# Double-buffering of the message tile in the edge-aggregation loop, with DVE steps reordered and the input-norm statistics moved into the new half

A Trainium2 kernel in raw Bass, reviewed for correctness before it was run.

## The reference

~~~python
import numpy as np
import jax
import jax.numpy as jnp
def _softmax(x, axis=-1):
    return jax.nn.softmax(x, axis=axis)
def _gelu(x):
    return jax.nn.gelu(x, approximate=True)
def _silu(x):
    return jax.nn.silu(x)
def _sigmoid(x):
    return jax.nn.sigmoid(x)
def _layernorm(x, axis=-1, eps=1e-05):
    m = jnp.mean(x, axis=axis, keepdims=True)
    v = jnp.var(x, axis=axis, keepdims=True)
    return (x - m) / jnp.sqrt(v + eps)
def _scatter_add(tgt, idx, src, axis=0):
    return tgt.at[idx].add(src)
def _segment_sum(src, seg, n):
    return jax.ops.segment_sum(src, seg, n)
kernel_name = 'mk_gps_d1_gnn_r8_ee1035'
def setup_inputs(seed: int=0):
    np.random.seed(seed)
    _w = jnp.asarray
    def _rec_inputs():
        import jax
        import jax.numpy as jnp
        _gk = jax.random.key(seed)
        x = -0.0003713 + 1 * jax.random.normal(jax.random.fold_in(_gk, 1), (6250, 256), jnp.float32)
        src = jax.random.randint(jax.random.fold_in(_gk, 2), (200000,), 0, 6250, jnp.int32)
        dst = jnp.minimum((6250 * jax.random.uniform(jax.random.fold_in(_gk, 3), (200000,)) ** 2.0).astype(jnp.int32), 49999)
        _o = jnp.argsort(dst, stable=True)
        src = src[_o]
        dst = dst[_o]
        return (x, src, dst)
    x, src, dst = _rec_inputs()
    def _L0_gnn_setup():
        import jax, jax.numpy as jnp
        import numpy as np
        N_NODES = 6250
        N_EDGES = 100000
        FEATURES = 256
        HEADS = 8
        HEAD_DIM = FEATURES // HEADS
        LAYERS = 3
        NEG_SLOPE_ATTN = 0.2
        NEG_SLOPE_ACT = 0.01
        def _gat_layer(x, W, al, ar, b, src, dst, apply_act):
            h = (x @ W).reshape(N_NODES, HEADS, HEAD_DIM)
            el = jnp.einsum('nhd,hd->nh', h, al)
            er = jnp.einsum('nhd,hd->nh', h, ar)
            e = jax.nn.leaky_relu(el[src] + er[dst], negative_slope=NEG_SLOPE_ATTN)
            m = jax.ops.segment_max(e, dst, num_segments=N_NODES)
            ex = jnp.exp(e - m[dst])
            s = jax.ops.segment_sum(ex, dst, num_segments=N_NODES)
            a = ex / s[dst]
            msg = h[src] * a[:, :, None]
            out = jax.ops.segment_sum(msg, dst, num_segments=N_NODES)
            out = out + b.reshape(1, HEADS, HEAD_DIM)
            out = out.reshape(N_NODES, FEATURES)
            if apply_act:
                out = jax.nn.leaky_relu(out, negative_slope=NEG_SLOPE_ACT)
            return out
        key = jax.random.key(seed)
        ks = jax.random.split(key, 7)
        x = jax.random.normal(ks[0], (N_NODES, FEATURES), dtype=jnp.float32)
        src = jax.random.randint(ks[1], (N_EDGES,), 0, N_NODES, dtype=jnp.int32)
        dst = jax.random.randint(ks[2], (N_EDGES,), 0, N_NODES, dtype=jnp.int32)
        W = jax.random.normal(ks[3], (LAYERS, FEATURES, FEATURES), dtype=jnp.float32) / np.sqrt(FEATURES)
        al = jax.random.normal(ks[4], (LAYERS, HEADS, HEAD_DIM), dtype=jnp.float32) * 0.1
        ar = jax.random.normal(ks[5], (LAYERS, HEADS, HEAD_DIM), dtype=jnp.float32) * 0.1
        b = jnp.zeros((LAYERS, FEATURES), dtype=jnp.float32)
        return {'x': x, 'src': src, 'dst': dst, 'W': W, 'al': al, 'ar': ar, 'b': b}
    _L0_gnn_all = _L0_gnn_setup()
    _L0_gnn_in = {k: v for k, v in _L0_gnn_all.items() if k in ('W', 'al', 'ar', 'b')}
    del _L0_gnn_all
    def _L0_mix_setup():
        import jax, jax.numpy as jnp
        import numpy as np
        NUM_HEADS = 8
        key = jax.random.key(seed)
        ks = jax.random.split(key, 5)
        B, N, C = (8, 2048, 256)
        x = jax.random.normal(ks[0], (B, N, C), dtype=jnp.float32)
        Wq = jax.random.normal(ks[1], (C, C), dtype=jnp.float32) * 0.02
        Wkv = jax.random.normal(ks[2], (2 * C, C), dtype=jnp.float32) * 0.02
        Wproj = jax.random.normal(ks[3], (C, C), dtype=jnp.float32) * 0.02
        bproj = jnp.zeros((C,), dtype=jnp.float32)
        return {'x': x, 'Wq': Wq, 'Wkv': Wkv, 'Wproj': Wproj, 'bproj': bproj}
    _L0_mix_all = _L0_mix_setup()
    _L0_mix_in = {k: v for k, v in _L0_mix_all.items() if k in ('Wq', 'Wkv', 'Wproj', 'bproj')}
    del _L0_mix_all
    def _L0_ffn_setup():
        import jax, jax.numpy as jnp
        import numpy as np
        E = 8
        K = 2
        D = 256
        H = 512
        DOUT = 256
        EPS = 1e-05
        key = jax.random.key(seed)
        ks = jax.random.split(key, 9)
        s = 0.02
        return {'x': jax.random.normal(ks[0], (4, 1024, D), jnp.float32), 'gamma': 1.0 + 0.05 * jax.random.normal(ks[1], (D,), jnp.float32), 'beta': 0.05 * jax.random.normal(ks[2], (D,), jnp.float32), 'Wr': 0.01 * jax.random.normal(ks[3], (D, E), jnp.float32), 'br': jnp.zeros((E,), jnp.float32), 'W1': s * jax.random.normal(ks[4], (E, D, H), jnp.float32), 'b1': s * jax.random.normal(ks[5], (E, H), jnp.float32), 'W2': s * jax.random.normal(ks[6], (E, H, DOUT), jnp.float32), 'b2': s * jax.random.normal(ks[7], (E, DOUT), jnp.float32)}
    _L0_ffn_all = _L0_ffn_setup()
    _L0_ffn_in = {k: v for k, v in _L0_ffn_all.items() if k in ('gamma', 'beta', 'Wr', 'br', 'W1', 'b1', 'W2', 'b2')}
    del _L0_ffn_all
    return {'x': x, 'src': src, 'dst': dst, 'L0_gnn_W': _L0_gnn_in['W'], 'L0_gnn_al': _L0_gnn_in['al'], 'L0_gnn_ar': _L0_gnn_in['ar'], 'L0_gnn_b': _L0_gnn_in['b'], 'L0_mix_Wq': _L0_mix_in['Wq'], 'L0_mix_Wkv': _L0_mix_in['Wkv'], 'L0_mix_Wproj': _L0_mix_in['Wproj'], 'L0_mix_bproj': _L0_mix_in['bproj'], 'L0_ffn_gamma': _L0_ffn_in['gamma'], 'L0_ffn_beta': _L0_ffn_in['beta'], 'L0_ffn_Wr': _L0_ffn_in['Wr'], 'L0_ffn_br': _L0_ffn_in['br'], 'L0_ffn_W1': _L0_ffn_in['W1'], 'L0_ffn_b1': _L0_ffn_in['b1'], 'L0_ffn_W2': _L0_ffn_in['W2'], 'L0_ffn_b2': _L0_ffn_in['b2']}
def reference(x, src, dst, L0_gnn_W, L0_gnn_al, L0_gnn_ar, L0_gnn_b, L0_mix_Wq, L0_mix_Wkv, L0_mix_Wproj, L0_mix_bproj, L0_ffn_gamma, L0_ffn_beta, L0_ffn_Wr, L0_ffn_br, L0_ffn_W1, L0_ffn_b1, L0_ffn_W2, L0_ffn_b2):
    import jax
    import jax.numpy as jnp
    def _L0_gnn_ref(x, src, dst, W, al, ar, b):
        import jax, jax.numpy as jnp
        import numpy as np
        N_NODES = 6250
        N_EDGES = 100000
        FEATURES = 256
        HEADS = 8
        HEAD_DIM = FEATURES // HEADS
        LAYERS = 3
        NEG_SLOPE_ATTN = 0.2
        NEG_SLOPE_ACT = 0.01
        def _gat_layer(x, W, al, ar, b, src, dst, apply_act):
            h = (x @ W).reshape(N_NODES, HEADS, HEAD_DIM)
            el = jnp.einsum('nhd,hd->nh', h, al)
            er = jnp.einsum('nhd,hd->nh', h, ar)
            e = jax.nn.leaky_relu(el[src] + er[dst], negative_slope=NEG_SLOPE_ATTN)
            m = jax.ops.segment_max(e, dst, num_segments=N_NODES)
            ex = jnp.exp(e - m[dst])
            s = jax.ops.segment_sum(ex, dst, num_segments=N_NODES)
            a = ex / s[dst]
            msg = h[src] * a[:, :, None]
            out = jax.ops.segment_sum(msg, dst, num_segments=N_NODES)
            out = out + b.reshape(1, HEADS, HEAD_DIM)
            out = out.reshape(N_NODES, FEATURES)
            if apply_act:
                out = jax.nn.leaky_relu(out, negative_slope=NEG_SLOPE_ACT)
            return out
        for i in range(LAYERS):
            x = _gat_layer(x, W[i], al[i], ar[i], b[i], src, dst, apply_act=i + 1 < LAYERS)
        return x
    def _L0_mix_ref(x, Wq, Wkv, Wproj, bproj):
        import jax, jax.numpy as jnp
        import numpy as np
        NUM_HEADS = 8
        B, N, C = x.shape
        h = NUM_HEADS
        d = C // h
        q = jnp.einsum('bnc,oc->bno', x, Wq).reshape(B, N, h, d).transpose(0, 2, 1, 3)
        kv = jnp.einsum('bnc,oc->bno', x, Wkv).reshape(B, N, 2, h, d)
        k = kv[:, :, 0].transpose(0, 2, 1, 3)
        v = kv[:, :, 1].transpose(0, 2, 1, 3)
        q = jax.nn.elu(q) + 1.0
        k = jax.nn.elu(k) + 1.0
        k_sum = k.sum(axis=2)
        D_inv = 1.0 / jnp.maximum(jnp.einsum('bhnd,bhd->bhn', q, k_sum), 1e-06)
        context = jnp.einsum('bhnd,bhne->bhde', k, v)
        attn = jnp.einsum('bhnd,bhde->bhne', q, context) * D_inv[..., None]
        out = attn.transpose(0, 2, 1, 3).reshape(B, N, C)
        out = jnp.einsum('bnc,oc->bno', out, Wproj) + bproj
        return out
    def _L0_ffn_ref(x, gamma, beta, Wr, br, W1, b1, W2, b2):
        import jax, jax.numpy as jnp
        import numpy as np
        E = 8
        K = 2
        D = 256
        H = 512
        DOUT = 256
        EPS = 1e-05
        mu = jnp.mean(x, axis=-1, keepdims=True)
        var = jnp.mean(jnp.square(x - mu), axis=-1, keepdims=True)
        xn = (x - mu) * jax.lax.rsqrt(var + EPS) * gamma + beta
        logits = jnp.einsum('bsd,de->bse', xn, Wr) + br
        top_vals, top_idx = jax.lax.top_k(logits, K)
        w = jax.nn.softmax(top_vals, axis=-1)
        w_full = jnp.einsum('bsk,bske->bse', w, jax.nn.one_hot(top_idx, E, dtype=w.dtype))
        y = jnp.zeros(x.shape[:-1] + (DOUT,), x.dtype)
        for e in range(E):
            h = jax.nn.gelu(jnp.einsum('bsd,dh->bsh', xn, W1[e]) + b1[e], approximate=False)
            y_e = jnp.einsum('bsh,hd->bsd', h, W2[e]) + b2[e]
            y = y + y_e * w_full[..., e, None]
        return y
    xn = _layernorm(x, axis=-1)
    x = x + _L0_gnn_ref(xn, src, dst, L0_gnn_W, L0_gnn_al, L0_gnn_ar, L0_gnn_b) + _L0_mix_ref(xn[None], L0_mix_Wq, L0_mix_Wkv, L0_mix_Wproj, L0_mix_bproj)[0]
    x = x + _L0_ffn_ref(_layernorm(x, axis=-1)[None], L0_ffn_gamma, L0_ffn_beta, L0_ffn_Wr, L0_ffn_br, L0_ffn_W1, L0_ffn_b1, L0_ffn_W2, L0_ffn_b2)[0]
    return x
_drawn_inputs = setup_inputs
def setup_inputs(seed=0):
    import zlib
    import numpy as np
    out = dict(_drawn_inputs(seed))
    spreads = {'L0_gnn_b': (0.0, 0.1), 'L0_mix_bproj': (0.0, 0.1), 'L0_ffn_br': (0.0, 0.1)}
    factors = {'L0_gnn_ar': 8.0,
     'L0_mix_Wq': 8.0,
     'L0_mix_Wkv': 8.0,
     'L0_mix_Wproj': 8.0,
     'L0_ffn_gamma': 6.063,
     'L0_ffn_beta': 4.857,
     'L0_ffn_b1': 8.0,
     'L0_ffn_b2': 4.323}
    for name, (base, spread) in spreads.items():
        noise = np.random.default_rng([zlib.crc32(name.encode()), seed]).standard_normal(out[name].shape)
        drawn = base * np.exp(spread * noise) if base else spread * noise
        out[name] = jnp.asarray(drawn.astype(out[name].dtype))
    for name, factor in factors.items():
        out[name] = (out[name] * factor).astype(out[name].dtype)
    return out
~~~

## The kernel before

This version passed the check below.

Parts that the change does not touch are left out, as marked.

~~~python
import numpy as np
import concourse.bass as bass
from concourse import mybir
from contextlib import ExitStack
F32 = mybir.dt.float32
BF16 = mybir.dt.bfloat16
I32 = mybir.dt.int32
U32 = mybir.dt.uint32
U16 = mybir.dt.uint16
ALU = mybir.AluOpType
ACT = mybir.ActivationFunctionType
AX = mybir.AxisListType
P = 128
N = 6250
E = 200000
C = 256
H = 8
D = C // H
LAYERS = 3
NT = -(-N // P)
NP = NT * P
CH = 4
SLOT = CH * P
RING = 4
LISTS = 2 * RING
LEAST = 5
BATCH = 4
CHUNK = 8
CTL = 10
THIRD = 21846
CELL = 64
SHIFT = (SLOT // CELL).bit_length() - 1
CELLS = 32
EP = CELLS * CELL * P
NO_NODE = 65535
BIG = 4096
EXT = C + 3 * H
MSG = H * (D + 1)
ROW = MSG + 2 * H
UV = 2 * H
SLOTS_MAX = EP // SLOT + LISTS
TOTAL_MAX = NT * SLOTS_MAX
PARTS = 3
EXPERTS = 8
HID = 512
HB = HID // P
SLOPE = 0.2
LEAK = 0.01
EPS = 1e-5
R_LOGIT, R_MAX, R_INDEX, R_D, R_T, R_W12, R_W = 0, 8, 16, 24, 28, 32, 40
SAFE = 60.0
LOW = -1e30
K_ID, K_IOTA, K_BASE, K_VALID, K_CELL, K_CINV, K_TRI, K_LAST, K_MASK, K_ONE, K_NODE = (
# ... lines 54 to 56 left out
K_PREV = K_NODE + NT + 1
K_NEXT = K_PREV + NT
K_ALL = K_NEXT + NT
# ... lines 60 to 77 left out
def build(nc, a, out):
    es = ExitStack()
    with es:
        def sb(name, shape, dt=F32):
            return es.enter_context(nc.sbuf_tensor(name, shape, dt))
        def sem(name):
            return es.enter_context(nc.semaphore(name))
        table = [nc.dram_tensor(f"table{l}", (NP, ROW), F32).ap() for l in range(LAYERS)]
        xnT_d = nc.dram_tensor("xnT_d", (NT, P, C), F32).ap()
        qT_d = nc.dram_tensor("qT_d", (NT, P, C), F32).ap()
        ctl_d = nc.dram_tensor("ctl_d", (NT, CTL), I32).ap()
        dst16_d = nc.dram_tensor("dst16_d", (EP,), U16).ap()
        row_lists = nc.dram_tensor("row_lists", ((TOTAL_MAX + 2 * CHUNK) * SLOT * 2,), I32).ap()
        dst_lists = nc.dram_tensor("dst_lists", ((TOTAL_MAX + 2 * CHUNK) * SLOT,), U16).ap()
# ... lines 92 to 107 left out
        wr = sb("wr", [P, 2, EXPERTS])
        gb = sb("gb", [P, 4])
        br = sb("br", [P, EXPERTS])
        eler = sb("eler", [P, NT, 3 * H])
        uvb = sb("uvb", [P, NT + 1, PARTS, UV], BF16)
        meta = sb("meta", [P, LISTS, CH, 2], I32)
        dstb = sb("dstb", [P, LISTS, SLOT], U16)
        iota_t = sb("iota_t", [P, P])
        gat = sb("gat", [P, RING, CH, ROW])
        dl = sb("dl", [P, CH])
        sel = sb("sel", [P, CH, P])
        selT = sb("selT", [P, SLOT], BF16)
        lg2 = sb("lg2", [P, CH, UV])
        lg = sb("lg", [P, CH, H])
        ex = sb("ex", [P, CH, H])
        msg = sb("msg", [P, CH, MSG])
        zb = sb("zb", [P, MSG], BF16)
        ctl = sb("ctl", [1, NT, CTL], I32)
        small = sb("small", [P, 256])
        ismall = sb("ismall", [P, 64], I32)
        mv = sb("mv", [P, NT, 2])
        bst = sb("bst", [P, 7, 6])
        bag = sb("bag", [P, 7, 2])
        rstd = sb("rstd", [P, NT])
        deviate = sb("deviate", [P, 1])[:]
        warm = sb("warm", [P, 2])
        xn = sb("xn", [P, 2, C])
        xT = sb("xT", [P, 2, 2, P])
        hrow = sb("hrow", [P, 2, ROW])
        rec = sb("rec", [P, H])
        region = sb("region", [P, 3584])
        dcell = region[:, 0:CELLS * CELL].bitcast(I32).rearrange("p (a b) -> p a b", b=CELL)
        albc = region[:, 2048:2048 + LAYERS * C].rearrange("p (l c) -> p l c", c=C)
        arbc = region[:, 2816:2816 + LAYERS * C].rearrange("p (l c) -> p l c", c=C)
        d16 = msg[:, :, :].rearrange("p c m -> p (c m)")[:, 0:EP // P // 2].bitcast(U16)
        hit = gat[:, :, :, :].rearrange("p a b c -> p (a b c)")
        xnTs = region[:, 0:256].rearrange("p (b n) -> p b n", b=2)
        span_flag = ismall[0:1, 8:9]
        seg = msg[:, :, :].rearrange("p c m -> p (c m)")[:, 0:H * P].rearrange("p (h n) -> p h n", h=H)
        uv = region[:, 256:256 + NT * UV].rearrange("p (t w) -> p t w", w=UV)
        neg = region[:, 256:768]
        epos = region[:, 768:1280]
        kq = region[:, 1280:1792]
        vx = region[:, 1792:1792 + C + 1]
        ctxm = region[:, 2060:2316].rearrange("p (b n) -> p b n", b=2)
        ksx = region[:, 2316:2572].rearrange("p (b n) -> p b n", b=2)
        qTs = region[:, 2572:2828].rearrange("p (b n) -> p b n", b=2)
        den = region[:, 2828:3084]
        ats = region[:, 3084:3340]
        gT = region[:, 0:1024].rearrange("p (s b n) -> p s b n", s=2, b=HB)
        yacc = region[:, 1024:1536].rearrange("p (s c) -> p s c", s=2)
        rt = region[:, 1536:1600]
        wT = region[0:EXPERTS, 1700:1828]
        mi8 = region[:, 1830:1838].bitcast(U32)
        def by_head(x):
            return x.rearrange("p (h d) -> p h d", h=H)
        bank = [es.enter_context(nc.psum_tensor(f"bank{i}", [P, 512], F32)) for i in range(8)]
        acc = bank[0]
        uv_p = bank[2]
        y_psum = (bank[1], bank[7])
        q_psum = bank[1][:, 0:C]
        tp = hp = bank[3]
        ex_p = bank[4][:, 0:CH * H].rearrange("p (c h) -> p c h", h=H)
        first_tp, first_hp = (tp, bank[2]), (bank[4], bank[5])
        bias_p = y_psum[1][:, C:2 * C]
        x_in, k_in, w_in, d_in, late_in = map(sem, ("x_in", "k_in", "w_in", "d_in", "late_in"))
        ext_ready, var_ready, std_ready, flags_ready, flagsT_ready, slots_ready, sums_ready, ctl_ready = map(
            sem, ("ext_ready", "var_ready", "std_ready", "flags_ready", "flagsT_ready", "slots_ready", "sums_ready",
                  "ctl_ready"))
        ctl_out, ctl_in, zeros_ready = sem("ctl_out"), sem("ctl_in"), sem("zeros_ready")
# ... lines 178 to 205 left out
        ROWS = [[16 * (NT // 2 + 2), 16 * (NT // 2 + 1)]] + [[16 * (NT + 1), 0]] * (LAYERS - 1)
        LATE = 12
        AHEAD = LISTS
# ... lines 209 to 228 left out
        def _(sp):
# ... lines 230 to 232 left out
            for l in range(LAYERS):
                sp.dma_start(wext[:, l, :, 0:C], a["W"][l].rearrange("(k p) c -> p k c", p=P)).then_inc(w_in, 16)
            sp.dma_start(albc, a["al"].rearrange("(a l) c -> a l c", a=1).to_broadcast([P, LAYERS, C])).then_inc(w_in, 16)
            sp.dma_start(arbc, a["ar"].rearrange("(a l) c -> a l c", a=1).to_broadcast([P, LAYERS, C])).then_inc(w_in, 16)
            for dst, src in ((b_bc[:], a["b"].rearrange("(a l) c -> a l c", a=1).to_broadcast([P, LAYERS, C])),
                             (bproj[:], a["bproj"].rearrange("(a c) -> a c", a=1).to_broadcast([P, C])),
# ... lines 239 to 247 left out
            sp.wait_ge(d16_ready, 1)
            sp.dma_start(dst16_d.rearrange("(p e) -> p e", p=P), d16).then_inc(d16_out, 16)
            sp.wait_ge(ctl_ready, 1)
            sp.dma_start(ctl_d, ismall[0:NT, 16:16 + CTL]).then_inc(ctl_out, 16)
# ... lines 252 to 294 left out
            for l in range(LAYERS):
                def edges_of(g, start, first):
                    return nc.s_assert_within(start + (g - first) * SLOT, 0, EP - SLOT,
                                              skip_runtime_bounds_check_because="a tile's slots end inside the padding")
                with sp.If(exact_asked(sp, l) > 0), sp.Fori(0, NT) as T:
                    _, start, _, last, shift, first = tile_loads(sp, T)
                    with sp.Fori(first, last + 1) as g:
                        sp.wait_ge(seg_free[l], g + shift)
                        sp.sem_inc(seg_taken, 1)
                        sp.dma_start(meta[:, 0, :, :].rearrange("p c w -> p (c w)"),
                                     a["edges"][bass.ds(2 * edges_of(g, start, first), SLOT * 2)].rearrange("(p f) -> p f", p=P)
                                     ).then_inc(seg_meta[l], 16)
                def load_batch(b):
# ... lines 308 to 311 left out
                    sp.dma_start(dstb[:, bass.ds(half, BATCH), :].rearrange("p s e -> p (s e)"),
                                 dst_lists[bass.ds(b * (BATCH * SLOT), BATCH * SLOT)].rearrange("(a e) -> a e", a=1).to_broadcast([P, BATCH * SLOT])
                                 ).then_inc(dst_in[l], 16)
                sp.wait_ge(slot_done[l], BATCH - 1)
                load_batch(0)
                sp.wait_ge(meta_in[l], 16)
                sp.wait_ge(dst_in[l], 16)
                sp.sem_inc(list_ready[l], BATCH - 1)
                with sp.Fori(1, LISTS // BATCH * rounds + 1) as b:
                    sp.wait_ge(slot_done[l], BATCH * b + (BATCH - 1))
                    sp.sem_inc(batch_taken, 1)
                    load_batch(b)
# ... lines 324 to 329 left out
        def _(pool):
# ... lines 331 to 334 left out
            for l in range(LAYERS):
# ... lines 336 to 339 left out
                def announce(r, turn):
                    pool.wait_ge(slot_in[l][r], 16 * CH * turn)
                    pool.sem_inc(gathered[l], 1)
                for b in range(len(row_out[l])):
                    if ROWS[l][b]:
                        pool.wait_ge(row_out[l][b], ROWS[l][b])
                with pool.If(exact_asked(pool, l) > 0), pool.Fori(0, NT) as T:
                    last, shift, first, _, _, _ = tile_slots(pool, T)
                    with pool.Fori(first, last + 1) as g:
                        pool.wait_ge(seg_meta[l], 16 * (g + shift))
                        pool.sem_inc(seg_taken, 1)
                        for c in range(CH):
                            gather_row(0, 0, c, seg_rows[l])
                pool.wait_ge(list_ready[l], 1)
                pool.wait_ge(slot_done[l], AHEAD)
                for c in range(CH):
                    gather_row(1, 1, c, slot_in[l][1])
                with pool.Fori(0, rounds) as i:
                    for j in range(LISTS):
                        m, before, r = (j + 2) % LISTS, (j + 1) % RING, (j + 2) % RING
                        if m % BATCH == 0:
                            pool.wait_ge(list_ready[l], LISTS * i + j + 2)
                            pool.sem_inc(round_taken, 1)
                        pool.wait_ge(slot_done[l], LISTS * i + (j + 2 + AHEAD - RING))
                        pool.sem_inc(round_taken, 1)
                        for c in range(CH):
                            gather_row(m, r, c, slot_in[l][r])
                            if c + 2 == CH:
                                announce(before, 2 * i + j // RING + 1)
                announce(1, 2 * rounds + 1)
        @block.scalar
        def _(act):
            def row_copy(T, b, l, turn, psum):
                act.wait_ge(row_out[l][b], 16 * turn)
                act.wait_ge(h_done[l], T + 1)
                act.activation(by_head(hrow[:, b, 0:MSG])[:, :, 0:D], psum[:, 0:C].rearrange("p (h d) -> p h d", h=H), ACT.Copy)
                act.activation(hrow[:, b, MSG:ROW], psum[:, C:C + UV], ACT.Copy)
                act.activation(eler[:, bass.ds(T, 1), :].rearrange("p a c -> p (a c)"), psum[:, C:EXT], ACT.Copy).then_inc(hp_free[l], 1)
            for b in range(2):
                act.sem_inc(row_out[0][b], 16)
                act.sem_inc(xT_out[b], 16)
            act.sem_inc(hp_free[0], 2)
            act.wait_ge(zeros_ready, 2)
            act.wait_ge(var_ready, 1)
            act.activation(rstd[:], rstd[:], ACT.Sqrt).then_inc(std_ready, 1)
            def first_copy(T, b, turn):
                act.wait_ge(xT_out[b], 16 * turn)
                act.wait_ge(xT_psum, T + 1)
                act.activation(xT[:, b, :, :].rearrange("p a b -> p (a b)"), first_tp[b][:, 0:C], ACT.Copy).then_inc(xT_ready, 1)
            first_copy(0, 0, 1)
            with act.Fori(0, NT // 2) as i:
                first_copy(2 * i + 1, 1, i + 1)
                row_copy(2 * i, 0, 0, i + 1, first_hp[0])
                first_copy(2 * i + 2, 0, i + 2)
                row_copy(2 * i + 1, 1, 0, i + 1, first_hp[1])
            row_copy(NT - 1, 0, 0, NT // 2 + 1, first_hp[0])
            for b in range(2):
                act.wait_ge(xT_out[b], ROWS[0][b])
            def deviation(T):
                act.wait_ge(f_var, T + 1)
                act.activation(deviate, deviate, ACT.Sqrt).then_inc(f_std, 1)
            def gelu(T, e):
                act.wait_ge(f_h, EXPERTS * T + e + 1)
# ... lines 403 to 422 left out
            for l in range(LAYERS):
# ... lines 424 to 431 left out
                def weigh(n):
                    act.wait_ge(logit_ready[l], n)
                    act.activation(ex[:], lg[:], ACT.Relu, scale=-1.0)
                    act.drain()
                    act.activation(ex_p, ex[:], ACT.Exp, scale=-1.0).then_inc(ex_ready[l], 1)
                def turned(T):
                    act.wait_ge(xoT_psum[l], T + 1)
# ... lines 439 to 459 left out
                def tile(T, previous):
# ... lines 461 to 480 left out
                    pairs(T, after)
                def experts(part, T, following, done, paired):
                    if part == 0 and T is not None:
                        gelu(T, 0)
# ... lines 485 to 506 left out
                    if paired:
                        warm_exp()
                def last_tile(T, expert, following, done):
                    pairs(T, lambda part: experts(part, expert, following, done, True))
                def load_input(T):
# ... lines 512 to 530 left out
                else:
# ... lines 532 to 540 left out
                    for part in range(5):
                        experts(part, NT - 2, NT - 1, NT - 3, False)
                    for part in range(5):
                        experts(part, NT - 1, None, NT - 2, False)
                    store_tile(NT - 1)
                if l == 0:
                    act.wait_ge(q_out, 16 * (NT + 1))
        @block.vector
        def _(dve):
# ... lines 550 to 554 left out
            for src, at in ((albc, C), (arbc, C + UV)):
                for l in range(LAYERS):
                    dve_v.tensor_tensor(hv[:, l], wext[:, l, :, 0:C], src[:, l:l + 1, :].to_broadcast([P, 2, C]), ALU.mult)
                dve.drain()
                dve_v.tensor_reduce(wflat[:, :, at:at + H], hr, AX.X, ALU.add)
                dve.drain()
            dve_v.tensor_scalar(wflat[:, :, C + H:C + UV], wflat[:, :, C:C + H], SLOPE, None, ALU.mult).then_inc(ext_ready, 1)
            def norm_stats(src, to):
                with dve.Fori(0, NT // 7) as i:
                    for j in range(7):
                        dve_v.bn_stats(bst[:, j, :], src(i, j))
                    dve.drain()
                    for j in range(7):
                        dve_v.bn_aggr(bag[:, j, :], bst[:, j, :])
                    dve.drain()
                    dve_v.tensor_copy(to[:, bass.ds(7 * i, 7), :], bag[:])
                    dve.drain()
            def res_tile(T):
                return res[:, bass.ds(T, 1), :].rearrange("p a c -> p (a c)")
            dve.wait_ge(x_in, 16)
            dve.wait_ge(k_in, 16)
            norm_stats(lambda i, j: res_tile(7 * i + j), mv)
            dve_v.tensor_scalar(rstd[:], mv[:, :, 1], EPS, None, ALU.add).then_inc(var_ready, 1)
            dve.wait_ge(d_in, 16)
            lo, hi = small[:, 0:CELLS], small[:, 32:32 + CELLS]
            dve_v.tensor_reduce(lo, dcell, AX.X, ALU.min)
            dve_v.tensor_reduce(hi, dcell, AX.X, ALU.max)
            top = small[:, 64:64 + NT]
            dve_v.tensor_scalar(top, base[:, 0:NT], float(P - 1), None, ALU.add)
            dve.drain()
            NC = NT * CELLS
            h1 = hit[:, 0:NC].rearrange("p (t c) -> p t c", t=NT)
            h2 = hit[:, NC:2 * NC].rearrange("p (t c) -> p t c", t=NT)
            cells = [P, NT, CELLS]
            dve_v.tensor_tensor(h1, lo.unsqueeze(1).to_broadcast(cells), top.unsqueeze(2).to_broadcast(cells), ALU.is_le)
            dve_v.tensor_tensor(h2, hi.unsqueeze(1).to_broadcast(cells), base[:, 0:NT].unsqueeze(2).to_broadcast(cells), ALU.is_ge)
            dve.drain()
            dve_v.tensor_tensor(h1, h1, h2, ALU.mult)
            dve.drain()
            fl = small[:, 128:128 + 2 * NT].rearrange("p (w t) -> p w t", w=2)
            for w, at in ((0, K_CELL), (1, K_CINV)):
                dve_v.tensor_tensor(h2, h1, kc[:, at:at + CELLS].unsqueeze(1).to_broadcast(cells), ALU.mult)
                dve.drain()
                dve_v.tensor_reduce(fl[:, w, :], h2, AX.X, ALU.max)
# ... lines 599 to 605 left out
            dve_v.tensor_scalar(lf[0:NT, 0:1], lf[0:NT, 0:1], 1.0, None, ALU.max)
            dve_v.tensor_scalar(lf[0:NT, 1:2], lf[0:NT, 1:2], -1.0, float(BIG), ALU.mult, ALU.add)
            dve.drain()
            dve_v.tensor_scalar(lf[0:NT, 2:3], lf[0:NT, 0:1], -1.0, None, ALU.add)
            dve.drain()
            dve_v.tensor_tensor(lf[0:NT, 1:2], lf[0:NT, 1:2], lf[0:NT, 2:3], ALU.min)
            dve.drain()
            dve_v.tensor_scalar(d16.rearrange("p (s c q) -> p s c q", c=CH, q=P),
                                dcell.rearrange("p a b -> p (a b)").rearrange("p (s q c) -> p s c q", c=CH, q=P),
                                float(NO_NODE), None, ALU.min).then_inc(d16_ready, 1)
# ... lines 616 to 646 left out
            dve_v.tensor_tensor(ring, slots_before, share, ALU.subtract)
            dve_v.tensor_scalar(ismall[0:NT, 4:5], slots_all, -1.0, float(LISTS * TOTAL_MAX + 1), ALU.mult, ALU.add)
            dve_v.tensor_scalar(ismall[0:NT, 5:6], slots_all, float(LISTS - 2), None, ALU.add)
            dve.drain()
# ... lines 651 to 655 left out
            dve.drain()
            dve_v.tensor_tensor(pad, pad, kc[0:NT, K_LAST:K_LAST + 1], ALU.mult)
            dve.drain()
            dve_v.tensor_tensor(held, held, pad, ALU.add)
            dve.drain()
            dve_v.tensor_tensor(last, ring, held, ALU.add)
            for j in range(2):
                dve_v.tensor_scalar(ismall[0:NT, 6 + j:7 + j], held, float(j - 2), float(THIRD), ALU.add, ALU.mult)
            dve.drain()
            dve_v.tensor_scalar(ismall[0:NT, 6:8], ismall[0:NT, 6:8], 16, None, ALU.logical_shift_right)
            dve_v.tensor_scalar(out_ctl[:, 1:2], low, float(SLOT), None, ALU.mult)
            dve_v.scalar_tensor_tensor(out_ctl[:, 2:3], ring, 1.0, share, ALU.add, ALU.add)
            dve_v.tensor_copy(out_ctl[:, 3:4], last)
            dve_v.tensor_tensor(out_ctl[:, 4:5], pairs_before, ring, ALU.subtract)
            dve_v.tensor_scalar(out_ctl[:, 5:6], ring, 1.0, None, ALU.add)
            dve_v.scalar_tensor_tensor(out_ctl[:, 8:9], last, 1.0, share_next, ALU.add, ALU.subtract)
            dve.drain()
            third = span[0:NT, 9:11]
            dve_v.tensor_copy(third, ismall[0:NT, 6:8])
            dve_v.tensor_scalar(ring, ring, 2.0, None, ALU.add)
            dve.drain()
            dve_v.tensor_tensor(ring, ring, third[:, 0:1], ALU.add)
            dve.drain()
            dve_v.tensor_tensor(third[:, 1:2], third[:, 1:2], ring, ALU.add)
            dve_v.tensor_copy(out_ctl[:, 6:7], ring)
            dve.drain()
            dve_v.tensor_copy(out_ctl[:, 7:8], third[:, 1:2]).then_inc(ctl_ready, 1)
            dve.wait_ge(std_ready, 1)
            dve_v.reciprocal(rstd[:], rstd[:])
            dve.drain()
            def first(T, b):
                dve.wait_ge(xn_free, T + 1)
                dve_v.tensor_scalar(xn[:, b, :], res_tile(T), mv[:, bass.ds(T, 1), 0:1].rearrange("p a b -> p (a b)"),
                                    rstd[:, bass.ds(T, 1)], ALU.subtract, ALU.mult).then_inc(xn_ready, 1)
            first(0, 0)
            with dve.Fori(0, NT // 2) as i:
                first(2 * i + 1, 1)
                first(2 * i + 2, 0)
            def normalise(T):
                dve.wait_ge(f_std, T + 1)
                dve_v.reciprocal(deviate, deviate)
                dve.drain()
                dve_v.tensor_scalar(xn[:, 1, :], res_tile(T), bag[:, 0, 0:1], deviate, ALU.subtract, ALU.mult).then_inc(f_xn, 1)
            def largest_two(T):
                lgt, mx, i8 = (rt[:, at:at + 8] for at in (R_LOGIT, R_MAX, R_INDEX))
# ... lines 701 to 709 left out
            def weights(T):
                i8, t, w12 = rt[:, R_INDEX:R_INDEX + 8], rt[:, R_T:R_T + 1], rt[:, R_W12:R_W12 + 2]
                wf, tmp = rt[:, R_W:R_W + EXPERTS], rt[:, R_LOGIT:R_LOGIT + EXPERTS]
                dve.wait_ge(f_t, T + 1)
                dve_v.tensor_scalar(w12[:, 0:1], t, 0.5, 0.5, ALU.mult, ALU.add)
                dve_v.tensor_scalar(w12[:, 1:2], t, -0.5, 0.5, ALU.mult, ALU.add)
                dve.drain()
                dve_v.tensor_scalar(wf, iota[:, 0:EXPERTS], i8[:, 0:1], w12[:, 0:1], ALU.is_equal, ALU.mult)
                dve_v.tensor_scalar(tmp, iota[:, 0:EXPERTS], i8[:, 1:2], w12[:, 1:2], ALU.is_equal, ALU.mult)
                dve.drain()
                dve_v.tensor_tensor(wf, wf, tmp, ALU.add).then_inc(f_w, 1)
# ... lines 721 to 723 left out
            def gather_expert(T, e):
# ... lines 725 to 727 left out
                dve_v.scalar_tensor_tensor(out_tile(T), y_psum[e % 2][:, 0:C], rt[:, R_W + e:R_W + e + 1],
                                           res_tile(T) if e == 0 else out_tile(T), ALU.mult, ALU.add).then_inc(f_yd, 1)
                dve.drain()
            def finish_tile(T):
# ... lines 732 to 754 left out
            def exact_maxima(l):
                dve.sem_inc(seg_free[l], 1)
                with dve.If(exact_asked(dve, l) > 0), dve.Fori(0, NT) as T:
                    last, shift, first, _, _, _ = tile_slots(dve, T)
                    dve_v.memset(seg, LOW)
                    with dve.Fori(first, last + 1) as g:
                        dve.wait_ge(seg_rows[l], 16 * CH * (g + shift))
                        dve_v.tensor_scalar(dl[:], meta[:, 0, :, 1:2].rearrange("p c w -> p (c w)"),
                                            base[:, bass.ds(T, 1)], None, ALU.subtract)
# ... lines 764 to 833 left out
            for l in range(LAYERS):
                dve.wait_ge(hp_free[l], NT + (2 if l == 0 else 1))
                reference_logits(l)
                dve.drain()
                dve.sem_inc(slot_done[l], AHEAD)
                dve.sem_inc(selT_ready[l], AHEAD)
                dve.sem_inc(agg_done[l], 1)
# ... lines 841 to 844 left out
                if l == 0:
                    dve.wait_ge(late_in, 16 * LATE)
                    dve_v.tensor_tensor(b_bc[:, 2, :], b_bc[:, 2, :], bproj[:], ALU.add)
                def selectT(g, T, done):
                    dve.wait_ge(list_ready[l], g)
                    dve_v.tensor_scalar(selT[:], dstb[:, bass.ds(g % LISTS, 1), :].rearrange("p a e -> p (a e)"),
                                        node[:, bass.ds(T, 1)], None, ALU.is_equal).then_inc(done, 1)
                selectT(1, 0, selT_first)
                def rows_of(g):
                    return gat[:, bass.ds(g % RING, 1), :, :].rearrange("p a c w -> p (a c) w")
                def logits(T, g, n, g_next, T_next, opening=False):
                    dve.wait_ge(uv_ready[l], n)
                    dve_v.tensor_reduce(lg2[:], uv_p[:, 0:CH * PARTS * UV].rearrange("p (c k w) -> p c w k", k=PARTS, w=UV), AX.X, ALU.add)
                    dve.drain()
                    dve.wait_ge(gathered[l], g)
                    dve_v.tensor_tensor(lg2[:], rows_of(g)[:, :, MSG:ROW], lg2[:], ALU.add)
                    dve.drain()
                    dve_v.tensor_tensor(lg[:], lg2[:, :, 0:H], lg2[:, :, H:UV], ALU.max).then_inc(logit_ready[l], 1)
                    selectT(g_next, T_next, selT_ready[l])
                    if opening:
                        dve_v.tensor_scalar(iota_t[:], iota, base[:, bass.ds(T, 1)], None, ALU.add)
                        dve.drain()
                    dve.wait_ge(agg_done[l], n)
                    dve_v.tensor_tensor(sel[:], iota_t[:].unsqueeze(1).to_broadcast([P, CH, P]),
                                        meta[:, bass.ds(g % LISTS, 1), :, 1:2].rearrange("p a c w -> p (a c) w").to_broadcast([P, CH, P]),
                                        ALU.is_equal)
                def messages(g, n, done):
                    dve.wait_ge(ex_ready[l], n)
                    dve_v.tensor_tensor(
                        msg[:].rearrange("p c (h d) -> p c h d", h=H),
                        rows_of(g)[:, :, 0:MSG].rearrange("p c (h d) -> p c h d", h=H),
                        ex_p.unsqueeze(3).to_broadcast([P, CH, H, D + 1]), ALU.mult).then_inc(done, 1)
                xo = xn[:, 0, :]
                def divide(T):
                    dve.wait_ge(acc_done[l], T + 1)
                    dve_v.tensor_scalar(rec[:], by_head(acc[:, 0:MSG])[:, :, D], 1e-37, None, ALU.max)
                    dve.drain()
                    dve_v.reciprocal(rec[:], rec[:])
                    dve.drain()
                    dve_v.tensor_tensor(by_head(xo), by_head(acc[:, 0:MSG])[:, :, 0:D],
                                        rec[:].unsqueeze(2).to_broadcast([P, H, D]), ALU.mult).then_inc(acc_free[l], 1)
                def activate(T):
                    dve.drain()
                    dve_v.tensor_tensor(xo, xo, b_bc[:, l, :], ALU.add)
                    dve.drain()
                    if l + 1 < LAYERS:
                        dve_v.scalar_tensor_tensor(xo, xo, LEAK, xo, ALU.mult, ALU.max).then_inc(xo_ready[l], 1)
                    else:
                        dve_v.tensor_tensor(res_tile(T), res_tile(T), xo, ALU.add)
                        dve.drain()
                        dve_v.bn_stats(bst[:, 0, :], res_tile(T))
                        dve.drain()
                        dve_v.bn_aggr(bag[:, 0, :], bst[:, 0, :])
                        dve.drain()
                        dve_v.tensor_scalar(deviate, bag[:, 0, 1:2], 1.0 + EPS, EPS * EPS, ALU.mult, ALU.add).then_inc(f_var, 1)
                def pairs(T, previous, after):
                    unshared, last, shift, first, end1, end2, g_next = tile_passes(dve, T)
                    n_first = dve.snap(first + shift)
                    logits(T, first, n_first, first + 1, T, True)
                    if previous is not None:
                        divide(previous)
                    messages(first, n_first, tile_first[l])
                    if previous is not None:
                        activate(previous)
                        dve.sem_inc(tile_opened, 1)
                        with dve.Fori(unshared, first + 2):
                            dve.sem_inc(slot_done[l], 1)
                    else:
                        dve.drain()
                        dve.sem_inc(slot_done[l], 1)
                    after(0)
                    for part, (begin, end) in enumerate(((first + 1, end1), (end1, end2), (end2, last))):
                        with dve.Fori(begin, end) as g:
                            n = dve.snap(g + shift)
                            logits(T, g, n, g + 1, T)
                            messages(g, n, slot_done[l])
                        after(1 + part)
                    n_last = dve.snap(last + shift)
                    logits(T, last, n_last, g_next, T + 1)
                    messages(last, n_last, tile_last[l])
                    after(4)
                def attend(T):
                    dve.wait_ge(at_psum, T + 1)
                    dve_v.tensor_scalar(den, bank[5][:, C:2 * C], 1e-6, None, ALU.max)
                    dve.drain()
                    dve_v.reciprocal(den, den)
                    dve.drain()
                    dve_v.tensor_tensor(ats, bank[5][:, 0:C], den, ALU.mult).then_inc(ats_ready, 1)
                def attended(T):
                    dve.wait_ge(o_psum, T + 1)
                    dve_v.tensor_tensor(res_tile(T), res_tile(T), bank[6][:, 0:C], ALU.add).then_inc(o_free, 1)
                def tile(T, previous):
                    def after(part):
                        if l == 0 and part == 2:
                            dve.wait_ge(v_ready, T + 1)
# ... lines 940 to 961 left out
                else:
                    dve.sem_inc(f_yd, 2)
                    def last_tile(T, expert, following, done):
                        def after(part):
                            if part == 0 and done is not None:
# ... lines 967 to 992 left out
        def _(pe):
# ... lines 994 to 1016 left out
            def turn_tile(src, s_done, tp=tp):
                pe.transpose(tp[:, 0:P], src[:, 0:P], ident)
                pe.transpose(tp[:, P:2 * P], src[:, P:C], ident).then_inc(s_done, 1)
            def first(T, b):
                pe.wait_ge(xn_ready, T + 2)
                turn_tile(xn[:, 1 - b, :], xT_psum, first_tp[1 - b])
# ... lines 1023 to 1079 left out
            for l in range(LAYERS):
# ... lines 1081 to 1084 left out
                def prepare(T):
                    for c in range(CH):
                        last = pe.matmul(uv_p[:, c * PARTS * UV:(c + 1) * PARTS * UV], selT[:, c * P:(c + 1) * P],
                                         uvb[:, bass.ds(T, 1), :, :].rearrange("p a k w -> p (a k w)"), start=True, stop=True)
                    last.then_inc(uv_ready[l], 1)
                def prepare_next(m, T):
                    pe.wait_ge(selT_ready[l], m)
                    prepare(T)
                with pe.If(exact_asked(pe, l) > 0), pe.Fori(0, NT) as T:
                    pe.wait_ge(seg_max[l], T + 1)
                    for h in range(H):
                        last = pe.transpose(bank[6 + h // 4][:, (h % 4) * P:(h % 4 + 1) * P], seg[:, h, :], ident)
                    last.then_inc(seg_turned[l], 1)
                pe.wait_ge(uvb_ready, l + 1)
                if l == 0:
                    pe.wait_ge(late_in, 16 * LATE)
                    pe.sem_inc(mix_free, 1)
                    for b in range(2):
                        zeros(bank[6 + b][:, 0:C + 1], True, False)
                pe.wait_ge(selT_first, l + 1)
                prepare(0)
                def aggregate():
                    for c in range(CH):
                        last = pe.matmul(acc[:, 0:MSG], sel[:, c, :], msg[:, c, :], start=False, stop=False)
                    last.then_inc(agg_done[l], 1)
                def pairs(T, after):
                    last, shift, first, end1, end2, _ = tile_slots(pe, T)
                    m0, m1, m2, m3 = (pe.snap(v + AHEAD) for v in (first, end1, end2, last))
                    prepare_next(m0 + shift, T)
                    pe.wait_ge(acc_free[l], T + 1)
                    zeros(acc[:, 0:MSG], True, False)
                    pe.wait_ge(tile_first[l], T + 1)
                    aggregate()
                    after(0)
                    for part, (begin, end) in enumerate(((m0 + 1, m1), (m1, m2), (m2, m3))):
                        with pe.Fori(begin, end) as m:
                            prepare_next(m + shift, T)
                            pe.wait_ge(slot_done[l], m)
                            aggregate()
                        after(1 + part)
                    prepare_next(m3 + shift, T + 1)
                    pe.wait_ge(tile_last[l], T + 1)
                    aggregate()
                    zeros(acc[:, 0:MSG], False, True).then_inc(acc_done[l], 1)
                    after(4)
                def turn_last(T):
                    pe.wait_ge(xo_ready[l], T + 1)
                    pe.wait_ge(hp_free[l + 1], T + 1)
                    turn_tile(xn[:, 0, :], xoT_psum[l])
                def project_last(T):
                    pe.wait_ge(xoT_ready[l], T + 1)
                    project(T, l + 1, 0, hp)
                def tile(T, previous):
                    def after(part):
                        if part == 0 and previous is not None:
                            turn_last(previous)
                        if part == 1:
                            if previous is not None:
# ... lines 1143 to 1159 left out
                        if part == 4 and l == 0:
                            pe.wait_ge(kq_ready, T + 1)
                            for b in range(2):
                                last = pe.matmul(bank[6 + b][:, 0:C + 1], kq[:, b * P:(b + 1) * P], vx, start=False, stop=False)
                            last.then_inc(mix_free, 1)
                        if part == 4 and l == 1:
# ... lines 1166 to 1189 left out
                if l == 0:
                    zeros(bank[6][:, 0:C + 1], False, True)
                    zeros(bank[7][:, 0:C + 1], False, True).then_inc(ctx_done, 1)
def kernel(**inputs):
    import concourse.bacc as bacc
# ... lines 1195 to 1212 left out
    for name, array in named.items():
        arrays[f"in_{name}"] = np.ascontiguousarray(array)
        aps[name] = nc.dram_tensor(f"in_{name}", array.shape, mybir.dt.from_np(array.dtype), kind="ExternalInput").ap()
    out = nc.dram_tensor("out_x", (NP, C), F32, kind="ExternalOutput").ap()
# ... lines 1217 to 1221 left out
~~~

## The change

The change lets VectorE build the messages of pass n while TensorE is still aggregating pass n-1. `msg` gets two halves, picked by `n % 2` on both engines. The product with the attention weights now runs before the wait on `agg_done`, and only the one-hot `sel`, which keeps a single buffer, still waits for the previous aggregation. To pay for the extra SBUF, `mv` and `rstd`, which are needed only in the first phase, become views of the second half.

~~~diff
--- before.py
+++ after.py
@@ -119,17 +119,15 @@
         selT = sb("selT", [P, SLOT], BF16)
         lg2 = sb("lg2", [P, CH, UV])
         lg = sb("lg", [P, CH, H])
         ex = sb("ex", [P, CH, H])
-        msg = sb("msg", [P, CH, MSG])
+        msg = sb("msg", [P, 2, CH, MSG])
         zb = sb("zb", [P, MSG], BF16)
         ctl = sb("ctl", [1, NT, CTL], I32)
         small = sb("small", [P, 256])
         ismall = sb("ismall", [P, 64], I32)
-        mv = sb("mv", [P, NT, 2])
         bst = sb("bst", [P, 7, 6])
         bag = sb("bag", [P, 7, 2])
-        rstd = sb("rstd", [P, NT])
         deviate = sb("deviate", [P, 1])[:]
         warm = sb("warm", [P, 2])
         xn = sb("xn", [P, 2, C])
         xT = sb("xT", [P, 2, 2, P])
@@ -138,13 +136,16 @@
         region = sb("region", [P, 3584])
         dcell = region[:, 0:CELLS * CELL].bitcast(I32).rearrange("p (a b) -> p a b", b=CELL)
         albc = region[:, 2048:2048 + LAYERS * C].rearrange("p (l c) -> p l c", c=C)
         arbc = region[:, 2816:2816 + LAYERS * C].rearrange("p (l c) -> p l c", c=C)
-        d16 = msg[:, :, :].rearrange("p c m -> p (c m)")[:, 0:EP // P // 2].bitcast(U16)
+        d16 = msg[:, 0, :, :].rearrange("p c m -> p (c m)")[:, 0:EP // P // 2].bitcast(U16)
         hit = gat[:, :, :, :].rearrange("p a b c -> p (a b c)")
         xnTs = region[:, 0:256].rearrange("p (b n) -> p b n", b=2)
         span_flag = ismall[0:1, 8:9]
-        seg = msg[:, :, :].rearrange("p c m -> p (c m)")[:, 0:H * P].rearrange("p (h n) -> p h n", h=H)
+        second = msg[:, 1, :, :].rearrange("p c m -> p (c m)")
+        mv = second[:, 0:2 * NT].rearrange("p (t w) -> p t w", w=2)
+        rstd = second[:, 2 * NT:3 * NT]
+        seg = msg[:, 0, :, :].rearrange("p c m -> p (c m)")[:, 0:H * P].rearrange("p (h n) -> p h n", h=H)
         uv = region[:, 256:256 + NT * UV].rearrange("p (t w) -> p t w", w=UV)
         neg = region[:, 256:768]
         epos = region[:, 768:1280]
         kq = region[:, 1280:1792]
@@ -380,9 +381,9 @@
                 act.sem_inc(xT_out[b], 16)
             act.sem_inc(hp_free[0], 2)
             act.wait_ge(zeros_ready, 2)
             act.wait_ge(var_ready, 1)
-            act.activation(rstd[:], rstd[:], ACT.Sqrt).then_inc(std_ready, 1)
+            act.activation(rstd, rstd, ACT.Sqrt).then_inc(std_ready, 1)
             def first_copy(T, b, turn):
                 act.wait_ge(xT_out[b], 16 * turn)
                 act.wait_ge(xT_psum, T + 1)
                 act.activation(xT[:, b, :, :].rearrange("p a b -> p (a b)"), first_tp[b][:, 0:C], ACT.Copy).then_inc(xT_ready, 1)
@@ -573,9 +574,9 @@
                 return res[:, bass.ds(T, 1), :].rearrange("p a c -> p (a c)")
             dve.wait_ge(x_in, 16)
             dve.wait_ge(k_in, 16)
             norm_stats(lambda i, j: res_tile(7 * i + j), mv)
-            dve_v.tensor_scalar(rstd[:], mv[:, :, 1], EPS, None, ALU.add).then_inc(var_ready, 1)
+            dve_v.tensor_scalar(rstd, mv[:, :, 1], EPS, None, ALU.add).then_inc(var_ready, 1)
             dve.wait_ge(d_in, 16)
             lo, hi = small[:, 0:CELLS], small[:, 32:32 + CELLS]
             dve_v.tensor_reduce(lo, dcell, AX.X, ALU.min)
             dve_v.tensor_reduce(hi, dcell, AX.X, ALU.max)
@@ -680,9 +681,9 @@
             dve_v.tensor_copy(out_ctl[:, 6:7], ring)
             dve.drain()
             dve_v.tensor_copy(out_ctl[:, 7:8], third[:, 1:2]).then_inc(ctl_ready, 1)
             dve.wait_ge(std_ready, 1)
-            dve_v.reciprocal(rstd[:], rstd[:])
+            dve_v.reciprocal(rstd, rstd)
             dve.drain()
             def first(T, b):
                 dve.wait_ge(xn_free, T + 1)
                 dve_v.tensor_scalar(xn[:, b, :], res_tile(T), mv[:, bass.ds(T, 1), 0:1].rearrange("p a b -> p (a b)"),
@@ -862,19 +863,19 @@
                     dve_v.tensor_tensor(lg[:], lg2[:, :, 0:H], lg2[:, :, H:UV], ALU.max).then_inc(logit_ready[l], 1)
                     selectT(g_next, T_next, selT_ready[l])
                     if opening:
                         dve_v.tensor_scalar(iota_t[:], iota, base[:, bass.ds(T, 1)], None, ALU.add)
-                        dve.drain()
+                def messages(g, n):
+                    dve.wait_ge(ex_ready[l], n)
+                    dve_v.tensor_tensor(
+                        msg[:, bass.ds(n % 2, 1), :, :].rearrange("p a c (h d) -> p (a c) h d", h=H),
+                        rows_of(g)[:, :, 0:MSG].rearrange("p c (h d) -> p c h d", h=H),
+                        ex_p.unsqueeze(3).to_broadcast([P, CH, H, D + 1]), ALU.mult)
+                def select(g, n, done):
                     dve.wait_ge(agg_done[l], n)
                     dve_v.tensor_tensor(sel[:], iota_t[:].unsqueeze(1).to_broadcast([P, CH, P]),
                                         meta[:, bass.ds(g % LISTS, 1), :, 1:2].rearrange("p a c w -> p (a c) w").to_broadcast([P, CH, P]),
-                                        ALU.is_equal)
-                def messages(g, n, done):
-                    dve.wait_ge(ex_ready[l], n)
-                    dve_v.tensor_tensor(
-                        msg[:].rearrange("p c (h d) -> p c h d", h=H),
-                        rows_of(g)[:, :, 0:MSG].rearrange("p c (h d) -> p c h d", h=H),
-                        ex_p.unsqueeze(3).to_broadcast([P, CH, H, D + 1]), ALU.mult).then_inc(done, 1)
+                                        ALU.is_equal).then_inc(done, 1)
                 xo = xn[:, 0, :]
                 def divide(T):
                     dve.wait_ge(acc_done[l], T + 1)
                     dve_v.tensor_scalar(rec[:], by_head(acc[:, 0:MSG])[:, :, D], 1e-37, None, ALU.max)
@@ -900,11 +901,12 @@
                 def pairs(T, previous, after):
                     unshared, last, shift, first, end1, end2, g_next = tile_passes(dve, T)
                     n_first = dve.snap(first + shift)
                     logits(T, first, n_first, first + 1, T, True)
+                    messages(first, n_first)
                     if previous is not None:
                         divide(previous)
-                    messages(first, n_first, tile_first[l])
+                    select(first, n_first, tile_first[l])
                     if previous is not None:
                         activate(previous)
                         dve.sem_inc(tile_opened, 1)
                         with dve.Fori(unshared, first + 2):
@@ -916,13 +918,15 @@
                     for part, (begin, end) in enumerate(((first + 1, end1), (end1, end2), (end2, last))):
                         with dve.Fori(begin, end) as g:
                             n = dve.snap(g + shift)
                             logits(T, g, n, g + 1, T)
-                            messages(g, n, slot_done[l])
+                            messages(g, n)
+                            select(g, n, slot_done[l])
                         after(1 + part)
                     n_last = dve.snap(last + shift)
                     logits(T, last, n_last, g_next, T + 1)
-                    messages(last, n_last, tile_last[l])
+                    messages(last, n_last)
+                    select(last, n_last, tile_last[l])
                     after(4)
                 def attend(T):
                     dve.wait_ge(at_psum, T + 1)
                     dve_v.tensor_scalar(den, bank[5][:, C:2 * C], 1e-6, None, ALU.max)
@@ -1102,30 +1106,33 @@
                     for b in range(2):
                         zeros(bank[6 + b][:, 0:C + 1], True, False)
                 pe.wait_ge(selT_first, l + 1)
                 prepare(0)
-                def aggregate():
+                def aggregate(n):
                     for c in range(CH):
-                        last = pe.matmul(acc[:, 0:MSG], sel[:, c, :], msg[:, c, :], start=False, stop=False)
+                        last = pe.matmul(acc[:, 0:MSG], sel[:, c, :], msg[:, bass.ds(n % 2, 1), c, :].rearrange("p a m -> p (a m)"), start=False, stop=False)
                     last.then_inc(agg_done[l], 1)
                 def pairs(T, after):
                     last, shift, first, end1, end2, _ = tile_slots(pe, T)
                     m0, m1, m2, m3 = (pe.snap(v + AHEAD) for v in (first, end1, end2, last))
-                    prepare_next(m0 + shift, T)
+                    n = pe.snap(m0 + shift)
+                    prepare_next(n, T)
                     pe.wait_ge(acc_free[l], T + 1)
                     zeros(acc[:, 0:MSG], True, False)
                     pe.wait_ge(tile_first[l], T + 1)
-                    aggregate()
+                    aggregate(n)
                     after(0)
                     for part, (begin, end) in enumerate(((m0 + 1, m1), (m1, m2), (m2, m3))):
                         with pe.Fori(begin, end) as m:
-                            prepare_next(m + shift, T)
+                            n = pe.snap(m + shift)
+                            prepare_next(n, T)
                             pe.wait_ge(slot_done[l], m)
-                            aggregate()
+                            aggregate(n)
                         after(1 + part)
-                    prepare_next(m3 + shift, T + 1)
+                    n = pe.snap(m3 + shift)
+                    prepare_next(n, T + 1)
                     pe.wait_ge(tile_last[l], T + 1)
-                    aggregate()
+                    aggregate(n)
                     zeros(acc[:, 0:MSG], False, True).then_inc(acc_done[l], 1)
                     after(4)
                 def turn_last(T):
                     pe.wait_ge(xo_ready[l], T + 1)
~~~

## The check

The check is the build for the chip, then a run in the instruction-level simulator with its race detector on. The run must end, and the outputs must be finite and agree with the reference within bounds. The ways it can end:

A. it passes
B. a data race: two accesses to the same memory (SBUF, PSUM or DRAM) that nothing orders, a PSUM bank conflict among them
C. a semaphore race: a wait that different increments can meet, or an increment or clear that is not ordered with a wait and can change what the wait sees
D. deadlock or hang: instructions wait on each other for ever, whether the build finds the cycle, the simulator stops, or the run times out
E. NaN or inf turns up in an output or on the way
F. wrong values: finite, but they differ from the reference by more than the check allows
G. a read of memory that was never written or still holds another tile's data, or an access out of bounds
H. the build refuses the kernel: no space, an operand or instruction that the hardware rules do not allow, or a check of the builder such as low-precision accumulation
I. the chip stops the program with an error

## The review, before the run

**`msg` halves.** `messages(g, n)` writes half `n % 2`, last read by `aggregate` of pass n-2. DVE has already run `select` of pass n-1, which waits `agg_done[l] >= n-1`. With the initial `dve.sem_inc(agg_done[l], 1)`, that means n-2 aggregations are finished. Safe.

**Parity.** DVE uses n = g + shift. PE uses m + shift with m = g + AHEAD. AHEAD = LISTS = 8 is even, so both pick the same half. n runs without gaps across tiles, as the `uv_ready[l], n` waits already require.

**`sel`.** It is rewritten only after `dve.wait_ge(agg_done[l], n)`, so aggregation n-1 has finished reading it. Safe.

**Signals to PE, Pool and SP.** `done` now sits on `select`, the later of the two DVE instructions. The old code also relied on a later instruction's increment to cover an earlier one (`sel` before `messages`). `slot_done` still follows the last reads of `gat` and `meta`. In the opening pass, a drain precedes the `slot_done` increments in both branches. Increment counts are unchanged.

**`ex_p`.** ACT rewrites it for n+1 only after `logit_ready`, which DVE raises after `messages(n)`. Safe.

**Deadlock.** `messages(first)` now precedes `divide(previous)`. It needs only ACT's `weigh`. Between PE's wait on `acc_free` and its wait on `tile_first` there is only `zeros(...)` without an increment, so nothing for ACT hangs on `divide`. No cycle found.

**`mv`/`rstd` in the second half.** Their uses are the first phase on DVE plus ACT's Sqrt, which `std_ready` orders. Half 1 is first overwritten at n = 1 of layer 0, after `reference_logits` and a drain. `d16` (1024 words) and `seg` (1024 words) fit in half 0 (1056 words).

**Layer boundary.** The `hp_free` wait puts all of the previous layer's aggregations before the next layer's n = 1.

**Space.** SBUF grows by 4224 - 588 = 3636 bytes per partition. Some of the allocations are not shown, so a small risk remains.

**Views.** The PE operand merges a size-1 dynamic dimension with `m`. That is a plain merge, and similar views already build.

**`iota_t`: the least trusted place.** In the opening pass `logits(..., True)` writes it with `dve_v.tensor_scalar(iota_t[:], iota, base[...], None, ALU.add)`. The `dve.drain()` that followed is gone, and `select` reads `iota_t` later on the same engine.

With a previous tile, `divide(previous)` lies between the two and contains drains, so the write is complete. With `previous is None`, the first tile of a layer, `divide` is skipped. The sequence is then: `iota_t` write, wait `ex_ready`, `messages`, wait `agg_done`, `select` reading `iota_t`. It has no drain.

Neither wait supplies the order:
- `ex_ready >= 1` comes from ACT, which waited on `logit_ready`. DVE raised that on the `lg` instruction, before `iota_t` was written.
- `agg_done >= 1` is met by DVE's own earlier `sem_inc`.
- The increment of `selectT` also precedes the write.

So no semaphore or drain orders this read after this write. The Trainium skill's VectorE page says the pipeline flush between DVE instructions does not make a same-engine read-after-write safe. It also reports that one intervening DVE instruction removed the stale read on silicon, so the chip might give right values here. A detector that works by ordering would still report it. Visible dependent DVE pairs in this file are separated by a drain or a semaphore, and ACT does the same between Relu and Exp, which suggests the check demands it.

**Numerics.** Values and summation order are unchanged.

Chances: A 29%, B 57%, C 2%, D 2%, E 1%, F 2%, G 1%, H 5%, I 1%.

Forecast: B.

## The result

The version failed with a data race.

~~~text
RaceCondition: Single-core race (core 0)
READ(iota_t) without proper synchronization with prior op WRITE(iota_t) which is DVE instruction #250, but this READ is only synchronized with DVE instructions through #248.
Prior Instruction I-3974 : DVE TensorScalarPtr out=[dt.float32@iota_t_set:[[128, 128], [1, 128]]] in=[dt.float32@kc_set+128:[[873, 128], [1, 128]], dt.float32@kc_set+256:[[873, 128], [1, 1]]] op0=AluOpType.add reverse0=False op1=AluOpType.bypass reverse1=False apply_transpose=False is_tensor_scalar_addr=False is_scalar_tensor_tensor=False is_tensor_tensor_scan=False negate_second_output=False 
Current Instruction I-3990 : DVE TensorTensor out=[dt.float32@sel_set:[[512, 128], [1, 512]]] in=[dt.float32@iota_t_set:[[128, 128], [0, 4], [1, 128]], dt.int32@meta_set:R[DVE_tmp_3999][[64, 128], [2, 4], [0, 128]]] op=AluOpType.is_equal  update:S[tile_first0]++1
~~~

## The repair

A later version passed the same check. Against the failing version:

~~~diff
--- before.py
+++ after.py
@@ -851,25 +851,25 @@
                     dve_v.tensor_scalar(selT[:], dstb[:, bass.ds(g % LISTS, 1), :].rearrange("p a e -> p (a e)"),
                                         node[:, bass.ds(T, 1)], None, ALU.is_equal).then_inc(done, 1)
                 selectT(1, 0, selT_first)
                 def rows_of(g):
                     return gat[:, bass.ds(g % RING, 1), :, :].rearrange("p a c w -> p (a c) w")
                 def logits(T, g, n, g_next, T_next, opening=False):
                     dve.wait_ge(uv_ready[l], n)
                     dve_v.tensor_reduce(lg2[:], uv_p[:, 0:CH * PARTS * UV].rearrange("p (c k w) -> p c w k", k=PARTS, w=UV), AX.X, ALU.add)
                     dve.drain()
+                    if opening:
+                        dve_v.tensor_scalar(iota_t[:], iota, base[:, bass.ds(T, 1)], None, ALU.add)
                     dve.wait_ge(gathered[l], g)
                     dve_v.tensor_tensor(lg2[:], rows_of(g)[:, :, MSG:ROW], lg2[:], ALU.add)
                     dve.drain()
                     dve_v.tensor_tensor(lg[:], lg2[:, :, 0:H], lg2[:, :, H:UV], ALU.max).then_inc(logit_ready[l], 1)
                     selectT(g_next, T_next, selT_ready[l])
-                    if opening:
-                        dve_v.tensor_scalar(iota_t[:], iota, base[:, bass.ds(T, 1)], None, ALU.add)
                 def messages(g, n):
                     dve.wait_ge(ex_ready[l], n)
                     dve_v.tensor_tensor(
                         msg[:, bass.ds(n % 2, 1), :, :].rearrange("p a c (h d) -> p (a c) h d", h=H),
                         rows_of(g)[:, :, 0:MSG].rearrange("p c (h d) -> p c h d", h=H),
                         ex_p.unsqueeze(3).to_broadcast([P, CH, H, D + 1]), ALU.mult)
                 def select(g, n, done):
                     dve.wait_ge(agg_done[l], n)
                     dve_v.tensor_tensor(sel[:], iota_t[:].unsqueeze(1).to_broadcast([P, CH, P]),
~~~

## Which parts matter

Each of these was run through the same check:

- only the part of the repair at lines 860 to 860 (from `dve.wait_ge(gathered[l], g)`) of the failing version: failed with a data race, as before
- only the part of the repair at lines 865 to 866 (from `if opening:`) of the failing version: read memory that it had not written, or went out of bounds ("RuntimeError: Attempt to read data for sbuf tensor iota_t (id: 25) accessed memory that's uninitialized")

## Why

**The fault.** `logits(..., opening=True)` writes `iota_t` with `dve_v.tensor_scalar(iota_t[:], iota, base[:, bass.ds(T, 1)], None, ALU.add)`. `select` reads it with `dve_v.tensor_tensor(sel[:], iota_t[:].unsqueeze(1)...`. Before the change a `dve.drain()` stood directly after the write. The change removed that drain when it moved the building of `sel` out of `logits` into `select`.

For a tile with a predecessor, `divide(previous)` runs between the write and the read. Its two `dve.drain()` calls restore the order. With `previous` equal to None, `divide` is skipped, and DVE runs this sequence:

1. the `lg` maximum, with `.then_inc(logit_ready[l], 1)`;
2. `selectT(g_next, T_next, selT_ready[l])`;
3. the write of `iota_t`;
4. `dve.wait_ge(ex_ready[l], n)` and the product into `msg`;
5. `dve.wait_ge(agg_done[l], n)` and the read of `iota_t`.

The only cross-engine chain back to DVE's recent work runs through ACT. `weigh` waits on `logit_ready`, then raises `ex_ready`. It therefore proves completion only up to the `lg` maximum.

The wait on `agg_done` adds nothing newer. For the first pass it is met by DVE's own `dve.sem_inc(agg_done[l], 1)`, which was issued before the tile began.

**How the message fits.** The tool calls the write #250 and says the read is synchronised through #248. Counting back over the instructions, #250 is the `iota_t` write, #249 is `selectT` and #248 is the `lg` maximum. The numbering of waits and drains is not shown, so this count is an inference, but it agrees exactly with the chain above.

The write's third operand is the fixed address `kc_set+256`, a single column, and not a register. That fits a constant tile number 0. The reader updates `tile_first0`, which places it in layer 0. Together they point to the branch without `divide`.

**The repair.** The write moves up, to just after the drain that follows the reduction into `lg2`. Two things now stand between it and the read:

- the drain between the `lg2` addition and the `lg` maximum;
- the chain through `logit_ready` and `ex_ready`, because the `lg` maximum now comes after the write.

The overwrite of the previous tile's `iota_t` stays safe, since the drain before the new place covers the last `select` of that tile.

Both parts of the repair are needed, because they are the two ends of one move. With only the new write at line 860, the old late write remains and the same race returns. With only the deletion at lines 865 to 866, nothing writes `iota_t` and the read meets uninitialised memory.

The move is a real ordering and does not merely silence the check. The rest of the change is untouched and passes with it: the two halves of `msg`, the parity of `n % 2`, the views for `mv` and `rstd`, and the moved `done` increments.

Restoring the deleted `dve.drain()` after the write in the opening pass would order the pair too (not run). The repair adds no drain.

**Not settled.** The tool stopped at layer 0. The calls that pass `previous` for the other layers are among the lines left out, so whether their first tiles would have raced as well is not shown.

## On a chip

Probably only the checker objects: the Trainium skill's VectorE page says a same-engine read after write can be stale without a semaphore, but that one intervening DVE instruction removed this in its measurements, and here the product into `msg` lies between. That page measured other instruction pairs and no run on a chip is shown, so harm is unlikely but not excluded.

## The review in hindsight

The review named the cause and the letter. The deciding step was to follow the `previous is None` branch on its own: "`divide` is skipped", and the remaining sequence "has no drain". It then tested each wait in that sequence by asking which DVE instruction its increment proves finished.

The statement that `logit_ready` is raised "on the `lg` instruction, before `iota_t` was written" is what the message's #248 against #250 expresses, if the count above is right. The review also separated the checker's rule from the likely behaviour on silicon, and took the drain and semaphore habit of the file as evidence of what the check demands. The places it closed as safe, including `msg` parity and the views in the second half, are borne out by the repaired version passing. No real flaw is visible.

## What to carry to other kernels

When a change moves a consumer or deletes a drain, list every producer on the same engine that the drain covered, and find for each what orders it now. Do this once per branch: a drain inside an optional step such as `divide(previous)` does not protect the first trip, where that step is skipped. A round trip through another engine proves at most the instructions up to the one that carried the increment, so a write issued after that instruction needs some other ordering. Moving such a write ahead of an existing drain and of that increment can order it without adding a drain; check then what orders the earlier reads of its buffer before the new place.
